# A change to a kernel

A Trainium2 kernel in raw Bass. Each change is traced through the code before it is run; then its result is given, and at the end why.

## The inputs

From the reference program:

~~~python
kernel_name = 'mk_metaformer_d2_conv_nhwc256_8b7306'
~~~

The reference program's inputs, by name, type and shape:

~~~text
x: float32 [8, 32, 32, 256]
L0_conv_Wq: float32 [256, 256]
L0_conv_Wk: float32 [256, 256]
L0_conv_Wv: float32 [256, 256]
L0_conv_Wo: float32 [256, 256]
L0_conv_ln_g: float32 [32]
L0_conv_ln_b: float32 [32]
L0_ffn_W_gat: float32 [256, 16]
L0_ffn_att_src: float32 [4, 4]
L0_ffn_att_dst: float32 [4, 4]
L0_ffn_b_gat: float32 [16]
L0_ffn_ln_gamma: float32 [16]
L0_ffn_ln_beta: float32 [16]
L0_ffn_W1: float32 [4, 256, 512]
L0_ffn_b1: float32 [4, 512]
L0_ffn_W2: float32 [4, 512, 256]
L0_ffn_b2: float32 [4, 256]
L0_ffn_edge_index: int32 [2, 1048576]
L1_conv_rhs: float32 [3, 3, 256, 256]
L1_ffn_W_gat: float32 [256, 16]
L1_ffn_att_src: float32 [4, 4]
L1_ffn_att_dst: float32 [4, 4]
L1_ffn_b_gat: float32 [16]
L1_ffn_ln_gamma: float32 [16]
L1_ffn_ln_beta: float32 [16]
L1_ffn_W1: float32 [4, 256, 512]
L1_ffn_b1: float32 [4, 512]
L1_ffn_W2: float32 [4, 512, 256]
L1_ffn_b2: float32 [4, 256]
L1_ffn_edge_index: int32 [2, 1048576]
~~~

## The kernel

This version passes the check below. Parts that the changes do not touch are left out, as marked.

~~~python
import numpy as np
import concourse.bass as bass
from concourse import mybir
from concourse.alu_op_type import AluOpType as ALU
from contextlib import ExitStack
F32 = mybir.dt.float32
BF16 = mybir.dt.bfloat16
I32 = mybir.dt.int32
U32 = mybir.dt.uint32
ACT = mybir.ActivationFunctionType
AX = mybir.AxisListType
B, N1, N2, C = 8, 32, 32, 256
L = N1 * N2
M = B * L
P = 128
TPB = L // P
NT = M // P
KK = C // P
# ... lines 19 to 77 left out
def attention_layer(nc, x_in, x_out, w, qcos_t, qsin_t, cos_t, sin_t, decay_t, ln_g, ln_b, ident_in, blk_in, sel_in):
    with ExitStack() as ctx:
# ... lines 80 to 82 left out
        def sem(name):
            return semaphores.new("at_" + name)
        decay = sb("decay", [P, H, MROW])
        qcos = sb("qcos", [P, KK, L])
        qsin = sb("qsin", [P, KK, L])
        cos = sb("cos", [P, L])
        sin = sb("sin", [P, L])
        wt = sb("wt", [P, 6, KK, C])
# ... lines 91 to 96 left out
        vsum = sb("vsum", [P, KK * H])
        xt = sb("xt", [P, TPB, C])
        xn = sb("xn", [P, TPB, C])
        g_t = xn[:, :, :].rearrange("p t c -> p (t c)").rearrange("p (k l) -> p k l", k=KK)
        xnT = sb("xnT", [P, KK, L])
        qr = sb("qr", [P, KK, L])
        kr = sb("kr", [P, KK, L])
        v = sb("v", [P, TPB, C])
        o = sb("o", [P, KK, L])
# ... lines 106 to 121 left out
        s_ident, s_wt, s_rot_t, s_small, s_cst, s_cen, s_csum = (
            sem(k) for k in ("ident", "wt", "rot_t", "small", "cst", "cen", "csum"))
        s_decay = [sem("decay0"), sem("decay1")]
        s_ring = [sem(f"ring{i}") for i in range(3)]
        s_x, s_xr, s_out, s_turn, s_go, s_go_p = (sem(k) for k in ("x", "xr", "out", "turn", "go", "go_p"))
        s_st, s_ag, s_ve, s_rstd, s_xn, s_tr = (sem(k) for k in ("st", "ag", "ve", "rstd", "xn", "tr"))
        s_proj, s_rot, s_vps, s_vc = (sem(k) for k in ("proj", "rot", "vps", "vc"))
        s_sc, s_a, s_av, s_den = (sem(k) for k in ("sc", "a", "av", "den"))
        s_o, s_dn, s_sqr, s_pq, s_var, s_rsd, s_bc, s_g, s_op = (
            sem(k) for k in ("o", "dn", "sqr", "pq", "var", "rsd", "bc", "g", "op"))
        pairs = bank_pairs()
        def counting(b, it):
# ... lines 134 to 137 left out
            def free(what, i, back=0):
                n = pairs[b - back, what, i][1]
                return n if it is None else it * (pairs[2, what, i][1] - pairs[1, what, i][1]) + n
            def drained(what, i, back=0):
                return free(what, i, back) + 1
            return at, slot, free, drained, 0 <= b < B, b < B - 1, b >= 1
# ... lines 144 to 147 left out
        def _(sp):
            def rows(ap, b, it):
                start = b * L if it is None else it * L + b * L
                return ap[bass.ds(start, L), :].rearrange("(t p) c -> p t c", p=P)
            def turn(b, it=None):
                at, slot, free, drained, main, head, tail = counting(b, it)
                if tail:
                    for i in range(2):
                        sp.wait_ge(s_ring[slot("op", i)], drained("op", i))
                        sp.sem_inc(s_turn, 1)
                    sp.dma_start(rows(x_out, b - 1, it), xt[:, :, :]).then_inc(s_out, 16)
                    sp.wait_ge(s_out, at(16, 0))
                    sp.sem_inc(s_turn, 1)
                if head:
                    if b == 0:
                        sp.wait_ge(s_xn, TPB)
                    sp.dma_start(xt[:, :, :], rows(x_in, b + 1, it)).then_inc(s_x, 16)
                if main:
                    if head:
                        sp.wait_ge(s_xn, at(TPB, 2 * TPB))
                        sp.sem_inc(s_turn, 1)
# ... lines 169 to 190 left out
        def _(pool):
            def turn(b, it=None):
                at, slot, free, drained, main, head, tail = counting(b, it)
# ... lines 194 to 246 left out
        def _(act):
            def turn(b, it=None):
                at, slot, free, drained, main, head, tail = counting(b, it)
# ... lines 250 to 304 left out
        def _(dve):
            def turn(b, it=None):
                at, slot, free, drained, main, head, tail = counting(b, it)
# ... lines 308 to 349 left out
                def statistics(first, n):
                    if first == 0:
                        dve.wait_ge(s_x, at(16, 32))
# ... lines 353 to 403 left out
            dve.scalar_tensor_tensor(wv, vsum[:, :].unsqueeze(2).to_broadcast([P, KK * H, KD]), -1.0 / KD, wv,
# ... lines 405 to 413 left out
        def _(pe):
            def turn(b, it=None):
                at, slot, free, drained, main, head, tail = counting(b, it)
                def scores(u):
# ... lines 418 to 420 left out
                    for p in range(2):
                        n = 2 * u + p
                        pe.wait_ge(s_ring[slot("s", n)], free("s", n))
# ... lines 424 to 455 left out
                def project(what, hq, i):
                    pe.wait_ge(s_ring[slot(what, i)], free(what, i))
                    for s in range(2):
                        for k in range(KK):
                            ins = pe.matmul(ps[slot(what, i)][:, s, :], wt[:, 2 * (i // 2) + s, k, P * hq:P * hq + P],
                                            xnT[:, k, HALF * (i % 2):HALF * (i % 2) + HALF], start=(k == 0), stop=(k == KK - 1))
                    ins.then_inc(s_proj, 1)
                def values(i):
                    pe.wait_ge(s_ring[slot("v", i)], free("v", i))
                    for r in range(4):
                        t = 4 * i + r
                        for k in range(KK):
                            ins = pe.matmul(ps[slot("v", i)][:, r // 2, C * (r % 2):C * (r % 2) + C], xnT[:, k, P * t:P * t + P],
                                            wt[:, 4, k, :], start=(k == 0), stop=(k == KK - 1))
                    ins.then_inc(s_vps, 1)
                def variance(g, back=0):
                    pe.wait_ge(s_pq, at(NGR, g + 1 - NGR * back))
                    pe.wait_ge(s_ring[slot("var", g)], free("var", g))
                    pe.matmul(ps[slot("var", g)][KD * g:KD * g + KD, 0, :], blk[:, :], pq[:, :], start=True, stop=True,
                              tile_position=(0, KD * g), skip_group_check=True).then_inc(s_var, 1)
                for u in range(NQ):
# ... lines 477 to 490 left out
                    if tail and u == SPREAD:
                        pe.wait_ge(s_rsd, at(2, 0))
                        for i in range(2):
                            pe.wait_ge(s_ring[slot("bc", i)], free("bc", i))
# ... lines 495 to 499 left out
                    if tail and u in OUT:
                        i = OUT[u]
                        pe.wait_ge(s_g, at(2, i - 1))
                        pe.wait_ge(s_ring[slot("op", i)], free("op", i))
                        for r in range(4):
                            t = 4 * i + r
                            for k in range(KK):
                                ins = pe.matmul(ps[slot("op", i)][:, r // 2, C * (r % 2):C * (r % 2) + C],
                                                g_t[:, k, P * t:P * t + P], wt[:, 5, k, :], start=(k == 0), stop=(k == KK - 1))
# ... lines 509 to 511 left out
                    if head and u in TRANS:
                        i = TRANS[u]
                        pe.wait_ge(s_xn, at(TPB, TPB + 4 * i + 4))
                        if b >= 0 or i > 0:
                            pe.wait_ge(s_ring[slot("tr", i)], free("tr", i))
                        for k in range(KK):
# ... lines 518 to 538 left out
def attention_constants():
# ... lines 540 to 551 left out
    qscale = np.repeat(r, KD, axis=0).reshape(KK, P, L).transpose(1, 0, 2)
# ... lines 553 to 562 left out
GH, GE = 4, 4
GF = GH * GE
# ... lines 565 to 584 left out
def edge_lists(nc, tag, edges, iota_in, codes, count, edges_left):
    with ExitStack() as ctx:
# ... lines 587 to 589 left out
        def sem(name):
            return semaphores.new(f"{tag}el_s_{name}")
# ... lines 592 to 622 left out
        s_in, s_vec, s_free, s_tot, s_top, s_zero = (
            sem("iota"), sem("vec"), sem("free"), sem("tot"), sem("top"), sem("zero"))
        s_edges = [sem("edges0"), sem("edges1")]
        s_one, s_hist, s_left, s_loop, s_own, s_all, s_turn = (
            sem(k) for k in ("one", "hist", "left", "loop", "own", "all", "turn_p"))
# ... lines 628 to 631 left out
        def _(sp):
            sp.dma_start(iota[:, :, :], iota_in).then_inc(s_in, 16)
            for c in range(NCH):
                if c >= 2:
                    sp.wait_ge(s_free, c - 1)
# ... lines 637 to 639 left out
        def _(pool):
            pool.memset(zero[:, :], 0.0).then_inc(s_zero, 1)
            pool.wait_ge(s_tot, 1)
            pool.partition_all_reduce(top[:, :], tot[:, :], P, bass.bass_isa.ReduceOp.max).then_inc(s_top, 1)
            pool.wait_ge(s_left, 1)
            n_passes = pool.value_load(passes[0:1, 0:1], min_val=1, max_val=LPASS)
            with pool.Fori(0, n_passes) as i:
                pool.wait_ge(s_own, i + 1)
                pool.sem_inc(s_turn, 1)
                pool.partition_all_reduce(n_all[:, :], n_own[:, :], P, bass.bass_isa.ReduceOp.max).then_inc(s_all, 1)
# ... lines 650 to 665 left out
        def _(dve):
            steps = [0]
            def then(ins):
                steps[0] += 1
                ins.then_inc(s_vec, 1)
                dve.wait_ge(s_vec, steps[0])
            dve.wait_ge(s_in, 16)
            for c in range(NCH):
# ... lines 674 to 695 left out
                dve.nop().then_inc(s_free, 1)
# ... lines 697 to 703 left out
            dve.nop().then_inc(s_left, 1)
            n_rounds = dve.value_load(rounds[0:1, 0:1], min_val=1, max_val=SEG // 8)
            dve.sem_clear(s_vec)
            with dve.Fori(0, n_rounds) as i:
# ... lines 708 to 727 left out
                dve.sem_clear(s_vec)
# ... lines 729 to 735 left out
            dve.sem_clear(s_vec)
            with dve.Fori(0, n_passes) as i:
# ... lines 738 to 755 left out
                dve.sem_clear(s_vec)
                with dve.Fori(0, n) as j:
                    steps[0] = 0
                    then(dve.max(m8[:, :], picked[:, :]))
                    then(dve.tensor_copy(codes[:, bass.ds((base + j) * 8, 8)], m8[:, :].bitcast(I32)))
                    then(dve.match_replace(picked[:, :], m8[:, :], picked[:, :], 0.0))
                    dve.sem_clear(s_vec)
                steps[0] = 0
                then(dve.tensor_tensor(edges_left[:, :], edges_left[:, :], blocks[:, :], ALU.add))
                dve.sem_clear(s_vec)
GTOK = 1024
NGT = M // GTOK
def edge_messages(nc, tag, x_in, tT, hs_rows, slots, found, codes, count, edges_left, state, w_gat, att_src, att_dst,
                  ident_in, first_in, above_in, part_in):
    with ExitStack() as ctx:
# ... lines 771 to 773 left out
        def sem(name):
            return semaphores.new(f"{tag}em_s_{name}")
# ... lines 776 to 781 left out
        wg = sb("wg", [P, KK, GF])
# ... lines 783 to 786 left out
        xnT = sb("xnT", [P, 2, KK, L])
# ... lines 788 to 854 left out
        s_const, s_none, s_mem, s_vec, s_turn, s_go, s_pgo = (sem(k) for k in ("const", "none", "mem", "vec", "turn", "go", "pgo"))
        s_x = [sem("x0"), sem("x1")]
        s_tT = [sem("tT0"), sem("tT1")]
        s_hs = [sem("hs0"), sem("hs1")]
        s_ve, s_sd, s_xn, s_tr, s_xnT, s_h, s_hsb, s_rows, s_last = (
            sem(k) for k in ("ve", "sd", "xn", "tr", "xnT", "h", "hsb", "rows", "last"))
        s_nums, s_nwin, s_zero, s_scat, s_tab, s_src, s_rout, s_row, s_found, s_end, s_again = (
            sem(k) for k in ("nums", "nwin", "zero", "scat", "tab", "src", "rout", "row", "found", "end", "again"))
        s_e0, s_p0, s_xm, s_xe, s_ym, s_ye, s_m, s_next = (sem(k) for k in ("e0", "p0", "xm", "xe", "ym", "ye", "m", "next"))
        s_scatter = [sem(f"scat{k}") for k in range(FLIGHT)]
        s_gat = [sem(f"gat{k}") for k in range(FLIGHT)]
        s_fnd = [sem(f"fnd{k}") for k in range(16)]
        HALFG = NGT // 2
        def exchange_semaphores(k):
            return {n: sem(f"{k}_{n}") for n in ("list", "one", "sel", "base", "rank", "to")}
# ... lines 870 to 872 left out
        def _(sp):
# ... lines 874 to 884 left out
            with sp.Fori(0, HALFG) as i:
                for s in range(2):
                    sp.wait_ge(s_xn, i * (2 * TPB) + (s * TPB + TPB))
                    sp.sem_inc(s_turn, 1)
                    sp.dma_start(xt[:, s, :, :], x_in[bass.ds(i * (2 * L) + s * L, L), :]
                                 .rearrange("(t p) c -> p t c", p=P)).then_inc(s_x[s], 16)
# ... lines 891 to 894 left out
            with sp.Fori(0, n) as m:
                sp.wait_ge(s_scat, m + 1)
                sp.sem_inc(s_turn, 1)
                sp.dma_start(raw[:, :], slots.rearrange("(p j) -> p j", j=JT)).then_inc(s_tab, 16)
                sp.wait_ge(s_tab, m * 16 + 16)
                sp.sem_inc(s_turn, 1)
                sp.dma_start(slots.rearrange("(p j) -> p j", j=JT), zeros[:, :]).then_inc(s_zero, 16)
                sp.wait_ge(s_rout, m + 1)
                sp.sem_inc(s_turn, 1)
# ... lines 904 to 906 left out
            sp.sem_inc(s_turn, 1)
        @block.gpsimd
        def _(pool):
            def scatter(x, n, earlier):
                pool.sem_inc(x["list"], 1)
                with pool.Fori(0, n) as i:
                    for q in range(JT // IDX):
                        pool.wait_ge(x["to"], i * (JT // IDX) + (q + 1))
                        pool.sem_inc(s_pgo, 1)
                        for j in range(IDX * q, IDX * q + IDX):
# ... lines 917 to 919 left out
                            pool.indirect_dma_start(slots.rearrange("(n c) -> n c", c=1),
                                                    bass.IndirectOffsetOnAxis(ap=to[:, j:j + 1].bitcast(U32), axis=0),
# ... lines 922 to 940 left out
            with pool.Fori(0, n) as m:
                pool.wait_ge(s_src, m + 1)
                pool.sem_inc(s_pgo, 1)
                for j in range(JT):
# ... lines 945 to 947 left out
                    pool.indirect_dma_start(g[:, j, :], None, hs_rows[:, :],
                                            bass.IndirectOffsetOnAxis(ap=i_src[:, j:j + 1].bitcast(U32), axis=0)).then_inc(s_gat[j % FLIGHT], 16)
                pool.wait_ge(s_found, m * 16 + 16)
                pool.sem_inc(s_pgo, 1)
                for c in range(NT):
# ... lines 953 to 955 left out
                    pool.indirect_dma_start(res[:, c, :], None, found[:, :],
                                            bass.IndirectOffsetOnAxis(ap=i_row[:, c:c + 1].bitcast(U32), axis=0)).then_inc(s_fnd[c % 16], 16)
# ... lines 958 to 968 left out
        def _(pe):
# ... lines 970 to 994 left out
            with pe.Fori(0, HALFG) as i:
                for s in range(2):
                    for t in range(TPB // 2):
                        pe.wait_ge(s_xn, i * (2 * TPB) + (2 * TPB + s * TPB + 2 * t + 2))
                        pe.wait_ge(s_xnT, i * 8 + (4 * s + t + 1))
                        for k in range(KK):
# ... lines 1001 to 1006 left out
                    for t in range(TPB):
                        for k in range(KK):
                            ins = pe.matmul(ps_h[s][:, t, :], xnT[:, s, k, P * t:P * t + P], wg[:, k, :],
                                            start=(k == 0), stop=(k == KK - 1))
# ... lines 1011 to 1013 left out
            with pe.Fori(0, n) as m:
                pe.wait_ge(s_next, m + 1)
                pe.sem_inc(s_turn, 1)
# ... lines 1017 to 1020 left out
                pe.sem_inc(s_turn, 1)
        @block.scalar
        def _(act):
# ... lines 1024 to 1026 left out
            with act.Fori(0, HALFG) as i:
                for s in range(2):
                    act.wait_ge(s_ve, i * 2 + (s + 1))
                    act.activation(sd[:, :], ve[:, :], ACT.Sqrt).then_inc(s_sd, 1)
                    for t in range(TPB // 2):
                        act.wait_ge(s_tr, i * 8 + (8 + 4 * s + t + 1))
                        act.activation(xnT[:, s, :, 2 * P * t:2 * P * t + 2 * P],
                                       ps[t % 2][:, :].rearrange("p (k c) -> p k c", k=KK), ACT.Copy).then_inc(s_xnT, 1)
                    act.wait_ge(s_xnT, i * 8 + (4 * s + 6))
                    act.dma_start(tT[bass.ds(i * 2 + s, 1), :, :, :].rearrange("a p k l -> p (a k l)"),
                                  xnT[:, s, :, :].rearrange("p k l -> p (k l)")).then_inc(s_tT[s], 16)
                    act.wait_ge(s_hsb, i * 2 + (s + 3))
                    act.dma_start(hs_rows[bass.ds(i * (2 * L) + s * L, L), :].rearrange("(t p) c -> p t c", p=P),
                                  hs[:, bass.ds(i * (2 * TPB) + s * TPB, TPB), :]).then_inc(s_hs[s], 16)
# ... lines 1041 to 1058 left out
        def _(dve):
            steps = [0]
            def then(ins):
                steps[0] += 1
                ins.then_inc(s_vec, 1)
                dve.wait_ge(s_vec, steps[0])
            def restart():
                dve.sem_clear(s_vec)
# ... lines 1067 to 1071 left out
            def places(x, n):
                then(dve.memset(base[:, :], 0.0))
                dve.nop().then_inc(x["base"], 1)
                restart()
                with dve.Fori(0, n) as i:
                    dve.wait_ge(x["list"], i + 1)
                    dve.sem_inc(s_go, 1)
                    then(dve.tensor_copy(list_part[:, :], codes[:, bass.ds(i * JT, JT)]))
# ... lines 1080 to 1117 left out
            dve.nop().then_inc(s_nums, 1)
# ... lines 1119 to 1123 left out
            dve.nop().then_inc(s_nwin, 1)
            restart()
            with dve.Fori(0, HALFG) as i:
                steps[0] = 0
                for s in range(2):
                    dve.wait_ge(s_x[s], i * 16 + 16)
# ... lines 1130 to 1144 left out
                    tiles = bass.ds(i * (2 * TPB) + s * TPB, TPB)
# ... lines 1146 to 1151 left out
                dve.sem_clear(s_vec)
# ... lines 1153 to 1184 left out
            dve.sem_clear(s_vec)
            with dve.Fori(0, n) as m:
# ... lines 1187 to 1242 left out
                dve.nop().then_inc(s_rout, 1)
# ... lines 1244 to 1248 left out
                dve.nop().then_inc(s_next, 1)
# ... lines 1250 to 1271 left out
                dve.sem_clear(s_vec)
# ... lines 1273 to 1275 left out
def expert_gates(nc, tag, state, gates, b_gat, ln_g, ln_b):
    with ExitStack() as ctx:
# ... lines 1278 to 1280 left out
        def sem(name):
            return semaphores.new(f"{tag}eg_s_{name}")
# ... lines 1283 to 1286 left out
        vec = sb("vec", [P, 3, GF])
# ... lines 1288 to 1298 left out
        s_in, s_vec, s_var, s_rstd, s_dif, s_ex = (sem(k) for k in ("in", "vec", "var", "rstd", "dif", "ex"))
        s_turn = sem("turn")
        block = ctx.enter_context(nc.Block())
        @block.sync
        def _(sp):
            for k, v_ in enumerate((b_gat, ln_g, ln_b)):
                sp.dma_start(vec[:, k, :], v_.to_broadcast([P, GF])).then_inc(s_in, 16)
# ... lines 1306 to 1309 left out
        @block.gpsimd
        def _(pool):
            pool.memset(nhalf[:, :], -0.5).then_inc(s_in, 1)
            pool.wait_ge(s_in, 16 * 3 + 1)
            pool.wait_ge(s_var, 1)
            pool.tensor_tensor(rstd[:, :], var[:, :], nhalf[:, :], ALU.pow).then_inc(s_rstd, 1)
        @block.vector
        def _(dve):
            steps = [0]
            def then(ins):
                steps[0] += 1
                ins.then_inc(s_vec, 1)
                dve.wait_ge(s_vec, steps[0])
            def over(a, n):
                return a.unsqueeze(2).to_broadcast([P, NT, n])
            dve.wait_ge(s_in, 16 * 3 + 1)
            then(dve.tensor_scalar(den, den, 1e-16, None, ALU.add))
            then(dve.reciprocal(t4[:, :, :], den))
            for h in range(GH):
                then(dve.tensor_tensor(acc[:, :, GE * h:GE * h + GE], state[:, :, GH + GE * h:GH + GE * h + GE],
                                       t4[:, :, h:h + 1].to_broadcast([P, NT, GE]), ALU.mult))
            then(dve.tensor_tensor(acc[:, :, :], acc[:, :, :], vec[:, 0:1, :].to_broadcast([P, NT, GF]), ALU.add))
            then(dve.tensor_reduce(mean[:, :], acc[:, :, :], AX.X, ALU.add))
            then(dve.tensor_scalar(mean[:, :], mean[:, :], 1.0 / GF, None, ALU.mult))
            then(dve.tensor_tensor(acc[:, :, :], acc[:, :, :], over(mean[:, :], GF), ALU.subtract))
            then(dve.tensor_tensor(t16[:, :, :], acc[:, :, :], acc[:, :, :], ALU.mult))
            then(dve.tensor_reduce(var[:, :], t16[:, :, :], AX.X, ALU.add))
            then(dve.tensor_scalar(var[:, :], var[:, :], 1.0 / GF, 1e-5, ALU.mult, ALU.add))
            dve.nop().then_inc(s_var, 1)
            dve.wait_ge(s_rstd, 1)
            then(dve.tensor_tensor(acc[:, :, :], acc[:, :, :], over(rstd[:, :], GF), ALU.mult))
            then(dve.tensor_tensor(acc[:, :, :], acc[:, :, :], vec[:, 1:2, :].to_broadcast([P, NT, GF]), ALU.mult))
            then(dve.tensor_tensor(acc[:, :, :], acc[:, :, :], vec[:, 2:3, :].to_broadcast([P, NT, GF]), ALU.add))
            then(dve.tensor_reduce(s[:, :, :], acc[:, :, :].rearrange("p t (h e) -> p t e h", e=GE), AX.X, ALU.add))
            then(dve.tensor_scalar(s[:, :, :], s[:, :, :], 1.0 / GH, None, ALU.mult))
            for e in range(GE):
                for f in range(GE):
                    if f == e:
                        continue
                    op = ALU.is_ge if f < e else ALU.is_gt
                    first = f == (1 if e == 0 else 0)
                    then(dve.tensor_tensor(b1[:, :], s[:, :, f], s[:, :, e], op))
                    if first:
                        then(dve.tensor_copy(beats[:, :, e], b1[:, :]))
                    else:
                        then(dve.tensor_tensor(beats[:, :, e], beats[:, :, e], b1[:, :], ALU.add))
            then(dve.tensor_scalar(is1[:, :, :], beats[:, :, :], 0.0, None, ALU.is_equal))
            then(dve.tensor_scalar(is2[:, :, :], beats[:, :, :], 1.0, None, ALU.is_equal))
            then(dve.tensor_tensor(t4[:, :, :], is1[:, :, :], s[:, :, :], ALU.mult))
            then(dve.tensor_reduce(top[:, :], t4[:, :, :], AX.X, ALU.add))
            then(dve.tensor_tensor(t4[:, :, :], is2[:, :, :], s[:, :, :], ALU.mult))
            then(dve.tensor_reduce(second[:, :], t4[:, :, :], AX.X, ALU.add))
            then(dve.tensor_tensor(w1[:, :], second[:, :], top[:, :], ALU.subtract))
            dve.nop().then_inc(s_dif, 1)
            dve.wait_ge(s_ex, 1)
            then(dve.tensor_scalar(b1[:, :], w2[:, :], 1.0, None, ALU.add))
            then(dve.reciprocal(w1[:, :], b1[:, :]))
            then(dve.tensor_tensor(b2[:, :], w2[:, :], w1[:, :], ALU.mult))
            then(dve.tensor_tensor(is1[:, :, :], is1[:, :, :], over(w1[:, :], GE), ALU.mult))
            then(dve.tensor_tensor(is2[:, :, :], is2[:, :, :], over(b2[:, :], GE), ALU.mult))
            then(dve.tensor_tensor(gates[:, :, :], is1[:, :, :], is2[:, :, :], ALU.add))
MT = 512
MTT = MT // P
HID = 512
MB = HID // P
def experts(nc, tag, x_in, x_out, tT, gates, w1_in, b1_in, w2_in, b2_in):
    with ExitStack() as ctx:
        def sb(name, shape, dt=F32):
            return ctx.enter_context(nc.sbuf_tensor(f"{tag}ex_{name}", shape, dt))
        semaphores = Semaphores(nc, ctx)
        def sem(name):
            return semaphores.new(f"{tag}ex_s_{name}")
        w1 = sb("w1", [P, GE, KK, HID])
        w2 = sb("w2", [P, GE, MB, C])
        b1 = sb("b1", [P, GE, MB])
        b2 = sb("b2", [P, GE, C])
        tt = sb("tt", [P, 2, KK, MT])
        xt = sb("xt", [P, 2, MTT, C])
        g4 = sb("g4", [P, 2, MTT, GE])
        hid = sb("hid", [P, 2, MB, MT])
# ... lines 1390 to 1398 stand in the diff
        block = ctx.enter_context(nc.Block())
        @block.sync
        def _(sp):
            sp.dma_start(w1[:, :, :, :], w1_in).then_inc(s_const, 16)
            sp.dma_start(w2[:, :, :, :], w2_in).then_inc(s_const, 16)
            sp.dma_start(b1[:, :, :], b1_in).then_inc(s_const, 16)
            for e in range(GE):
# ... lines 1406 to 1417 stand in the diff
            with pe.Fori(0, NS // 2) as i:
# ... lines 1419 to 1434 stand in the diff
                        for r in range(2):
                            t = 2 * q + r
                            for m in range(MB):
                                ins = pe.matmul(ps2[bank][:, r, :], hid[:, n % 2, m, P * t:P * t + P], w2[:, e, m, :],
                                                start=(m == 0), stop=(m == MB - 1))
                        ins.then_inc(s_down, 1)
                for n in range(2 * GE):
                    up(n)
                    if n:
                        down(n - 1)
                down(2 * GE - 1)
# ... lines 1446 to 1452 stand in the diff
                    for m in range(MB):
                        act.wait_ge(s_up, i * (2 * UP) + (n * MB + m + 1))
                        act.activation(hid[:, n % 2, m, :], ps1[m][:, :], ACT.Gelu,
                                       bias=b1[:, n % GE, m:m + 1]).then_inc(s_act, 1)
        @block.gpsimd
        def _(pool):
            pool.sem_inc(s_down, 3)
            with pool.Fori(0, NS // 2) as i:
                for s in range(2):
# ... lines 1462 to 1481 stand in the diff
                    for e in range(GE):
                        for t in range(MTT):
                            ins = dve.scalar_tensor_tensor(xt[:, s, t, :], b2[:, e, :], g4[:, s, t, e:e + 1],
                                                           xt[:, s, t, :], ALU.mult, ALU.add)
                        ins.then_inc(s_vec, 1)
                        done += 1
                        dve.wait_ge(s_vec, done)
                    for e in range(GE):
                        n = s * GE + e
                        for q in range(2):
                            dve.wait_ge(s_down, i * (2 * DN) + (3 + 2 * n + q + 1))
                            if e > 0:
                                dve.wait_ge(s_add, i * (2 * DN) + (4 + 2 * n + q - 1))
                            for r in range(2):
                                t = 2 * q + r
                                ins = dve.scalar_tensor_tensor(xt[:, s, t, :], ps2[(2 * n + q) % 4][:, r, :],
                                                               g4[:, s, t, e:e + 1], xt[:, s, t, :], ALU.mult, ALU.add)
                            ins.then_inc(s_add, 1)
                dve.sem_clear(s_vec)
ROUND = 12582912.0
QMAX = 127.0
TAPS = 9
PADR = N1 + 2
def conv_layer(nc, x_in, x_out, rhs_in, ident_in):
    with ExitStack() as ctx:
        def sb(name, shape, dt=F32):
            return ctx.enter_context(nc.sbuf_tensor(f"cv_{name}", shape, dt))
        semaphores = Semaphores(nc, ctx)
        def sem(name):
            return semaphores.new(f"cv_s_{name}")
        ident = sb("ident", [P, P])
        identb = sb("identb", [P, P], BF16)
        w = sb("w", [P, KK, TAPS, C])
        qw = sb("qw", [P, KK, TAPS, C], BF16)
        wmax = sb("wmax", [P, C])
        wall = sb("wall", [P, C])
        s_rhs = sb("s_rhs", [P, C])
        r_rhs = sb("r_rhs", [P, C])
        xt = sb("xt", [P, 2, TPB, C])
        xn = sb("xn", [P, TPB, C])
        q = sb("q", [P, 2, TPB, C], BF16)
        pad = sb("pad", [P, 2, KK, 3, PADR, N2], BF16)
        y = sb("y", [P, 2, C])
        stats = sb("stats", [P, TPB, 6])
        mv = sb("mv", [P, TPB, 2])
        ve = sb("ve", [P, TPB])
        nhalf = sb("nhalf", [P, TPB])
        rstd = sb("rstd", [P, TPB])
        amax = sb("amax", [P, 1])
        aall = sb("aall", [P, 1])
        s_lhs = sb("s_lhs", [P, 2])
        r_lhs = sb("r_lhs", [P, 2])
        ps_t = [ctx.enter_context(nc.psum_tensor(f"cv_pt{i}", [P, KK, P], BF16)) for i in range(2)]
        ps_o = [ctx.enter_context(nc.psum_tensor(f"cv_po{i}", [P, C], F32)) for i in range(4)]
        s_const, s_mem, s_wm, s_wa, s_w, s_vec = (sem(k) for k in ("const", "mem", "wm", "wa", "w", "vec"))
        s_x = [sem("x0"), sem("x1")]
        s_out = [sem("out0"), sem("out1")]
        s_ve, s_rstd, s_am, s_aa, s_q, s_tr, s_pad, s_o, s_y, s_free = (
            sem(k) for k in ("ve", "rstd", "am", "aa", "q", "tr", "pad", "o", "y", "free"))
        NB = B // 2
        s_turn = sem("turn")
        block = ctx.enter_context(nc.Block())
        @block.sync
        def _(sp):
            sp.dma_start(ident[:, :], ident_in).then_inc(s_const, 16)
            sp.dma_start(w[:, :, :, :], rhs_in).then_inc(s_const, 16)
            with sp.Fori(0, NB) as i:
                for s in range(2):
                    sp.wait_ge(s_free, i * 2 + (s + 1))
                    sp.sem_inc(s_turn, 1)
                    sp.dma_start(xt[:, s, :, :], x_in[bass.ds(i * (2 * L) + s * L, L), :]
                                 .rearrange("(t p) c -> p t c", p=P)).then_inc(s_x[s], 16)
        @block.gpsimd
        def _(pool):
            pool.memset(nhalf[:, :], -0.5)
            pool.memset(pad[:, :, :, :, :, :], 0.0).then_inc(s_mem, 1)
            pool.wait_ge(s_mem, 1)
            pool.wait_ge(s_wm, 1)
            pool.partition_all_reduce(wall[:, :], wmax[:, :], P, bass.bass_isa.ReduceOp.max).then_inc(s_wa, 1)
            pool.sem_inc(s_free, 2)
            with pool.Fori(0, NB) as i:
                for s in range(2):
# ... lines 1564 to 1567 left out
                    pool.partition_all_reduce(aall[:, :], amax[:, :], P, bass.bass_isa.ReduceOp.max).then_inc(s_aa, 1)
        @block.scalar
        def _(act):
            act.wait_ge(s_mem, 1)
            with act.Fori(0, NB) as i:
# ... lines 1573 to 1584 left out
                for s in range(2):
                    act.wait_ge(s_y, i * (2 * TPB) + (4 + s * TPB + TPB))
                    act.dma_start(x_out[bass.ds(i * (2 * L) + s * L, L), :].rearrange("(t p) c -> p t c", p=P),
                                  xt[:, s, :, :]).then_inc(s_out[s], 16)
                for s in range(2):
                    act.wait_ge(s_out[s], i * 16 + 16)
                    act.sem_inc(s_free, 1)
# ... lines 1592 to 1594 left out
        def _(dve):
            steps = [0]
            def then(ins):
                steps[0] += 1
                ins.then_inc(s_vec, 1)
                dve.wait_ge(s_vec, steps[0])
# ... lines 1601 to 1608 left out
            for k in range(KK):
# ... lines 1610 to 1614 left out
            dve.nop().then_inc(s_w, 1)
            dve.sem_clear(s_vec)
            dve.sem_inc(s_o, 2 * TPB)
            with dve.Fori(0, NB) as i:
                steps[0] = 0
                def prepare(s):
                    dve.wait_ge(s_x[s], i * 16 + 16)
# ... lines 1622 to 1640 left out
                    dve.nop().then_inc(s_q, 1)
# ... lines 1642 to 1652 left out
                dve.sem_clear(s_vec)
        @block.tensor
        def _(pe):
# ... lines 1656 to 1658 left out
            with pe.Fori(0, NB) as i:
                for s in range(2):
                    pe.wait_ge(s_q, i * 2 + (s + 1))
                    for t in range(TPB):
                        n = s * TPB + t
                        pe.wait_ge(s_pad, i * (2 * TPB) + (n + 1))
                        for k in range(KK):
                            ins = pe.transpose(ps_t[t % 2][:, k, :], q[:, s, t, P * k:P * k + P], identb[:, :])
                        ins.then_inc(s_tr, 1)
                for s in range(2):
                    pe.wait_ge(s_pad, i * (2 * TPB) + (2 + s * TPB + TPB))
                    for t in range(TPB):
                        n = s * TPB + t
                        pe.wait_ge(s_y, i * (2 * TPB) + (n + 1))
                        for a in range(KK * TAPS):
                            k, tap = a // TAPS, a % TAPS
                            dy, dx = tap // 3, tap % 3
                            ins = pe.matmul(ps_o[t % 4][:, :], pad[:, s, k, dx, 4 * t + dy:4 * t + dy + 4, :].rearrange("p r c -> p (r c)"),
                                            qw[:, k, tap, :], start=(a == 0), stop=(a == KK * TAPS - 1))
                        ins.then_inc(s_o, 1)
def build(nc, a, out):
    def dram(name, shape):
        return nc.dram_tensor(name, shape, F32).ap()
    x1, x2, x3 = (dram(n, (M, C)) for n in ("x1", "x2", "x3"))
    tT = dram("tT", (NGT, P, KK, GTOK))
# ... lines 1684 to 1686 left out
    def gated_experts(layer, x_in, x_out):
# ... lines 1688 to 1690 left out
        with ExitStack() as ctx:
# ... lines 1692 to 1695 left out
            with ExitStack() as inner:
# ... lines 1697 to 1700 left out
                edge_messages(nc, tag, x_in, tT, hs_rows, slots, found, codes, count, left, state, w["w_gat"], w["att_src"],
                              w["att_dst"], a["ident"], a["first"], a["above"], (a["part"], a["iota_row"]))
            expert_gates(nc, tag, state, gates, w["b_gat"], w["ln_gamma"], w["ln_beta"])
            experts(nc, tag, x_in, x_out, tT, gates, w["w1"], w["b1"], w["w2"], w["b2"])
    attention_layer(nc, a["x"], x1, a["w_att"], a["qcos"], a["qsin"], a["cos"], a["sin"], a["decay"], a["ln_g"], a["ln_b"],
                    a["ident"], a["blk"], a["sel"])
    gated_experts(0, x1, x2)
    conv_layer(nc, x2, x3, a["rhs"], a["ident"])
    gated_experts(1, x3, out)
def kernel(**inputs):
# ... lines 1711 to 1719 left out
    arrays = {
# ... lines 1721 to 1730 left out
        "rhs": np.ascontiguousarray(inputs["L1_conv_rhs"].reshape(TAPS, KK, P, C).transpose(2, 1, 0, 3)),
    }
    for layer in range(2):
# ... lines 1734 to 1737 left out
        arrays[t + "b1"] = np.ascontiguousarray(inputs[f + "b1"].reshape(GE, MB, P).transpose(2, 0, 1))
# ... lines 1739 to 1748 left out
~~~

## The check

Each version is built for the chip and then run in the instruction-level simulator with its race detector on. The run must end, and the outputs must be finite and agree with the reference within bounds. A version can fail by a data race, a semaphore race, a deadlock, NaN or inf, wrong values, a read of memory that it has not written, or a refusal by the build. The simulator fills memory that was never written with NaN and refuses most reads of bytes that still belong to an earlier tile.

## Change 1, to the kernel above

~~~diff
--- before.py
+++ after.py
@@ -1390,9 +1390,11 @@
         ps1 = [ctx.enter_context(nc.psum_tensor(f"{tag}ex_p{i}", [P, MT], F32)) for i in range(4)]
         ps2 = [ctx.enter_context(nc.psum_tensor(f"{tag}ex_q{i}", [P, 2, C], F32)) for i in range(4)]
         s_const = sem("const")
+        s_x = [sem("x0"), sem("x1")]
         s_t = [sem("t0"), sem("t1")]
+        s_free = [sem("free0"), sem("free1")]
         s_out = [sem("out0"), sem("out1")]
-        s_up, s_act, s_down, s_add, s_vec, s_free = (sem(k) for k in ("up", "act", "down", "add", "vec", "free"))
+        s_up, s_act, s_down, s_add, s_vec = (sem(k) for k in ("up", "act", "down", "add", "vec"))
         NS = M // MT
         UP, DN = GE * MB, GE * 2
         s_turn = sem("turn")
@@ -1406,12 +1408,14 @@
                 sp.dma_start(b2[:, e, :], b2_in[e:e + 1, :].to_broadcast([P, C])).then_inc(s_const, 16)
             with sp.Fori(0, NS // 2) as i:
                 for s in range(2):
-                    sp.wait_ge(s_free, i * 2 + (s + 1))
+                    sp.wait_ge(s_act, i * (2 * UP) + (MB + (s + 1) * UP))
+                    sp.sem_inc(s_turn, 1)
+                    sp.dma_start(tt[:, s, :, :].rearrange("p k l -> p (k l)").rearrange("p (k l) -> p k l", k=KK),
+                                 tT[bass.ds(i, 1), :, :, MT * s:MT * s + MT].rearrange("a p k l -> p (a k) l")).then_inc(s_t[s], 16)
+                    sp.wait_ge(s_free[s], i + 1)
                     sp.sem_inc(s_turn, 1)
                     sp.dma_start(xt[:, s, :, :], x_in[bass.ds(i * (2 * MT) + s * MT, MT), :]
-                                 .rearrange("(t p) c -> p t c", p=P)).then_inc(s_t[s], 16)
-                    sp.dma_start(tt[:, s, :, :].rearrange("p k l -> p (k l)").rearrange("p (k l) -> p k l", k=KK),
-                                 tT[bass.ds(i, 1), :, :, MT * s:MT * s + MT].rearrange("a p k l -> p (a k) l")).then_inc(s_t[s], 16)
+                                 .rearrange("(t p) c -> p t c", p=P)).then_inc(s_x[s], 16)
         @block.tensor
         def _(pe):
             pe.wait_ge(s_const, 16 * (3 + GE))
@@ -1419,16 +1423,16 @@
                 def up(n):
                     s, e = n // GE, n % GE
                     if e == 0:
-                        pe.wait_ge(s_t[s], i * 32 + 32)
+                        pe.wait_ge(s_t[s], i * 16 + 16)
                     for m in range(MB):
-                        pe.wait_ge(s_act, i * (2 * UP) + (n * MB + m + 1))
+                        pe.wait_ge(s_act, i * (2 * UP) + (2 * UP + n * MB + m + 1))
                         for k in range(KK):
                             ins = pe.matmul(ps1[m][:, :], w1[:, e, k, P * m:P * m + P], tt[:, s, k, :],
                                             start=(k == 0), stop=(k == KK - 1))
                         ins.then_inc(s_up, 1)
                 def down(n):
                     e = n % GE
-                    pe.wait_ge(s_act, i * (2 * UP) + (n * MB + 2 * MB))
+                    pe.wait_ge(s_act, i * (2 * UP) + (2 * UP + n * MB + 2 * MB))
                     for q in range(2):
                         pe.wait_ge(s_add, i * (2 * DN) + (2 * n + q + 1))
                         bank = (2 * n + q) % 4
@@ -1446,7 +1450,7 @@
         @block.scalar
         def _(act):
             act.wait_ge(s_const, 16 * (3 + GE))
-            act.sem_inc(s_act, MB)
+            act.sem_inc(s_act, MB + 2 * UP)
             with act.Fori(0, NS // 2) as i:
                 for n in range(2 * GE):
                     act.wait_ge(s_down, i * (2 * DN) + (2 * n + 1))
@@ -1462,20 +1466,20 @@
                     pool.wait_ge(s_add, i * (2 * DN) + (4 + s * DN + DN))
                     pool.dma_start(x_out[bass.ds(i * (2 * MT) + s * MT, MT), :].rearrange("(t p) c -> p t c", p=P),
                                    xt[:, s, :, :]).then_inc(s_out[s], 16)
-                for s in range(2):
                     pool.wait_ge(s_out[s], i * 16 + 16)
-                    pool.sem_inc(s_free, 1)
+                    pool.sem_inc(s_free[s], 1)
             for s in range(2):
                 pool.wait_ge(s_out[s], 16 * (NS // 2))
         @block.vector
         def _(dve):
             dve.wait_ge(s_const, 16 * (3 + GE))
             dve.sem_inc(s_add, 4)
-            dve.sem_inc(s_free, 2)
+            for s in range(2):
+                dve.sem_inc(s_free[s], 1)
             with dve.Fori(0, NS // 2) as i:
                 done = 0
                 for s in range(2):
-                    dve.wait_ge(s_t[s], i * 32 + 32)
+                    dve.wait_ge(s_x[s], i * 16 + 16)
                     dve.tensor_copy(g4[:, s, :, :], gates[:, bass.ds(i * (2 * MTT) + s * MTT, MTT), :]).then_inc(s_vec, 1)
                     done += 1
                     dve.wait_ge(s_vec, done)
~~~

### Trace

1. The hunks, in order.
 - Semaphores: adds `s_x[0..1]`, turns `s_free` into a pair, and drops the single "free".
 - SP loop: the `tt` load comes first and is gated on `s_act`. The `xt` load is gated on `s_free[s]` and now counts into `s_x[s]`.
 - PE: the `s_t` threshold goes from 32 to 16 per trip. Both `s_act` thresholds gain `2 * UP`.
 - ACT: the `s_act` preset goes from `MB` to `MB + 2 * UP`.
 - Pool: the `s_out` wait and the `s_free[s]` increment move into the store's `for s` loop.
 - DVE: presets each `s_free[s]` by 1 and waits on `s_x[s]` instead of `s_t[s]`.

2. Constants. MT = 512 and M = 8192, so NS = 16 and each loop makes 8 trips. GE = MB = 4, so UP = 16 and DN = 8. The `n` loops run 0..7, giving 2*UP = 32 gelus, 32 up groups, 16 down groups and 16 adds per trip. No buffer shape changes. The semaphore count rises by three to 15 in this block, while the attention block already creates more than 40. The new names x0, x1, free0 and free1 clash with none in the list. Every printed use of `s_free` in `experts` is now indexed: SP, Pool and DVE. No lines of `experts` are left out.

3. The `s_act` shift. The preset is 36 and each gelu adds 1. PE `up(0)`, i=0, waits for `32 + m + 1`, that is 33..36, all met by the preset. `up(1)` with m=0 waits for 37, the first gelu, which is the reader that frees `ps1[0]`. `down(0)` waits for 32 + 8 = 40, so four gelus have filled `hid[:, 0]`. At i=1, `up(0)` with m=0 waits for 32 + 33 = 65, the 29th gelu of trip 0 (n=7, m=0), the last reader of `ps1[0]`. At i=7, `down(7)` waits for 224 + 32 + 28 + 8 = 292, and the total is 36 + 256 = 292. Both PE thresholds moved by exactly the amount of the preset.

4. Does SP overwrite `tt` while PE reads it? SP waits for `i * (2 * UP) + (MB + (s + 1) * UP)`.
 - i=0: 20 and 36, both met by the preset; the slots are unused then.
 - i=1, s=0: 52 = 36 + 16, the 16th gelu (n=3, m=3). That gelu waited for `s_up` at 16, so all groups of `up(0)`..`up(3)` are done, the only readers of `tt[:, 0]`. The increment sits on the last matmul of each k pair, and the Trainium skill's TensorE page says matmuls start and complete in program order, so the k=0 read is covered too.
 - i=1, s=1: 68 = 36 + 32, which covers `up(4)`..`up(7)`, the readers of `tt[:, 1]`.
 - i=7: 244 and 260, each being the same point of trip 6.
 The gelu itself also has to complete before its count. The write-after-read closes on the `s_up` wait followed by the gelu's `then_inc(s_act, 1)`.

5. Does PE read `tt` before it lands? `s_t[s]` now receives one DMA of 16 per trip, and PE waits for `i * 16 + 16`. A DMA-engine warning applies: two DMAs in flight on one semaphore can satisfy a wait early with partial counts. The next DMA on `s_t[0]` is issued only after `s_act` reaches 52, which follows PE's wait at 16 through `up`, `s_up` and the gelu. So only one is in flight per semaphore, and each wait is ordered before the following increment. The old pair of loads sharing `s_t[s]` is gone, so 16 is the right count.

6. `xt` load and its consumers. The load counts into `s_x[s]`, and DVE waits for `i * 16 + 16` before it copies the gates or touches `xt`. PE never reads `xt`, and DVE never reads `tt`, so splitting the semaphore removes no needed wait. The next load of `xt[:, s]` needs `s_free[s]` at i + 1. For i=1, s=0 that is 2: DVE's preset plus Pool's increment after `s_out[0]` reached 16. Pool stored after `s_add` reached 4 + 8 = 12, all eight adds of slot 0. For s=1 it stored after 20, all sixteen. So the adds, the store's read and the reload are in a chain, and the same chain orders DVE's `s_x[s]` wait before the next increment of `s_x[s]`.

7. `g4` lost an indirect ordering; does the copy still follow its readers? Formerly DVE's wait came after both slots had been stored. At i=1, s=0 the `tensor_copy` into `g4[:, 0]` now follows `s_x[0]` at 32, which follows `s_free[0]` at 2 and so `s_add` at 12. All slot-0 readers of `g4` and `xt` are complete by then: the b2 additions end with an `s_vec` wait, and the down adds are covered by 12. Slot 1 is separated by index and has the same chain through 20. The `s_vec` clear and its counting are unaltered.

8. Semaphore races on `s_free[s]`, which DVE and Pool both increment. Could Pool's increment satisfy SP's first wait at 1 in place of the preset? Pool's first comes after the store, after the adds, after `s_x[s]`, after SP's load, which follows that first wait. The preset also precedes every add on DVE. In later trips the wait at i + 1 needs the previous trip's Pool increment, and the next one depends on the load issued after the wait. Only ACT raises `s_act`, so SP as a second waiter just compares against a rising count, and nothing clears it in the loop. `s_out[s]` is waited for before that slot's next store, since Pool now waits directly behind each one.

9. Deadlock. SP issues all seven constant loads before its first `s_act` wait, and ACT's preset needs only those loads. In trip 0 SP passes 20, 1, 36 and 1 on presets alone, so both slots load without any compute. In trip 1 SP blocks on 52, then `s_free[0]` at 2, then 68, then `s_free[1]` at 2, all of which depend on trip 0 alone. Those needs finish because trip 0 has both inputs. Could Pool, blocked on `s_out[0]`, starve something? That store needs no later instruction, and slot 1's adds do not wait for Pool. `s_down` is preset before the Pool loop. The same dependence holds for each later trip, so no cycle appears.

10. Remaining places. The `ps2` waits (`s_add`) and `hid` waits (`s_down`) are untouched, and neither depended on the removed `s_t` count. The DMA shapes, slices and issuing queues are the old ones: `tT` is indexed 0..7 over NGT = 8, and `MT * s` reaches 1024 = GTOK. `s_turn` is only incremented. Pool's final waits at 128 match eight stores of 16.

11. Forecast: no fault was found. The riskiest new access is the early `tt` reload, released by ACT's count while `xt` is still in use. It closes on `sp.wait_ge(s_act, i * (2 * UP) + (MB + (s + 1) * UP))`, which at 52 and 68 names exactly the gelus behind each slot's last matmul. The version should end with unchanged arithmetic and pass.

Verdict before the run: it passes the check (chance of passing: 94 in 100).

### Result

The version passed the check. It also gave the right result on a Trainium2 chip.

## Why change 1 passed

A near version failed with a data race:

~~~text
RaceCondition: Single-core race (core 0)
WRITE(l0ex_tt) without proper synchronization with prior op READ(l0ex_tt) which is PE instruction #6645, but this WRITE is only synchronized with PE instructions through #6622. The current op is SDMA packets on HWDGE queue of SP (qSPDynamicHW) engines 0,1,2,3,4,5,6,7,8,9,10,11,12,13,14,15 (#95 on engine 0).
Prior Instruction I-12285 :  PE Matmult wait:S[l0ex_s_act]>=R[PE_tmp_12282] out=[dt.float32@l0ex_p3_set:[[512, 128], [1, 512]]] in=[dt.float32@l0ex_tt_set:[[2048, 128], [1, 512]], dt.float32@l0ex_w1_set+3456:[[4096, 128], [1, 128]]] start_tensor_calc=True stop_tensor_calc=False tile_size=(128, 128) tile_position=(0, 0) 
[cut]
~~~

From that version to this one (the hunks that bear on the fault; 2 others are left out):

~~~diff
--- before.py
+++ after.py
@@ -1409,5 +1409,5 @@
             with sp.Fori(0, NS // 2) as i:
                 for s in range(2):
-                    sp.wait_ge(s_used, i * 2 + (s + 1))
+                    sp.wait_ge(s_act, i * (2 * UP) + (MB + (s + 1) * UP))
                     sp.sem_inc(s_turn, 1)
                     sp.dma_start(tt[:, s, :, :].rearrange("p k l -> p (k l)").rearrange("p (k l) -> p k l", k=KK),
@@ -1420,5 +1420,4 @@
         def _(pe):
             pe.wait_ge(s_const, 16 * (3 + GE))
-            pe.sem_inc(s_used, 2)
             with pe.Fori(0, NS // 2) as i:
                 def up(n):
@@ -1427,14 +1426,12 @@
                         pe.wait_ge(s_t[s], i * 16 + 16)
                     for m in range(MB):
-                        pe.wait_ge(s_act, i * (2 * UP) + (n * MB + m + 1))
+                        pe.wait_ge(s_act, i * (2 * UP) + (2 * UP + n * MB + m + 1))
                         for k in range(KK):
                             ins = pe.matmul(ps1[m][:, :], w1[:, e, k, P * m:P * m + P], tt[:, s, k, :],
                                             start=(k == 0), stop=(k == KK - 1))
                         ins.then_inc(s_up, 1)
-                    if e == GE - 1:
-                        pe.nop().then_inc(s_used, 1)
                 def down(n):
                     e = n % GE
-                    pe.wait_ge(s_act, i * (2 * UP) + (n * MB + 2 * MB))
+                    pe.wait_ge(s_act, i * (2 * UP) + (2 * UP + n * MB + 2 * MB))
                     for q in range(2):
                         pe.wait_ge(s_add, i * (2 * DN) + (2 * n + q + 1))
~~~

The easiest place to break was the new early reload of `tt[:, s]`, issued while other work of the trip still runs. It holds because SP waits on `sp.wait_ge(s_act, i * (2 * UP) + (MB + (s + 1) * UP))`. At i=1 that is 52 for slot 0: the preset 36 plus 16 gelus. Each gelu first waited for `s_up`, which sits on the last matmul of its group, so the count proves that `up(0)`..`up(3)` completed. For slot 1, 68 proves `up(4)`..`up(7)`.

The near version gated the same load on `s_used`, raised by `pe.nop().then_inc(s_used, 1)` after the last group of a slot. The Trainium skill's PSUM page says that a nop is a sequencer instruction whose increment can fire while the matmul is in flight, so it is no completion signal. The message fits: the write to `l0ex_tt` is ordered with PE only through #6622, while the read is #6645, a matmul into `l0ex_p3` with `stop_tensor_calc=False`, the k=0 matmul of an m=3 group. The operands name the group: the `w1` offset 3456 is 3 * 1024 + 3 * 128, so e = 3, k = 0 and m = 3, and `l0ex_tt` at offset 0 is slot 0. So it belongs to `up(3)`, the last group of slot 0, and the nop comes right after that group's k=1 matmul. The rule comes from the skill page, and the message shows the missing order.

The trace in hindsight. The forecast was right. Step 4 decided it: the `tt` reload follows a gelu that follows the last matmul's increment. Recounted: 20, 36, 52, 68, 244 and 260 hold, as do 292 in step 3 and 12 and 20 in step 6.

Step 9's seven constant loads hold as 3 + GE = 7. Two details are loose, and neither changes a conclusion. In step 10, `MT * s` reaches only 512; the slice end `MT * s + MT` is what reaches 1024 = GTOK. In step 7, the old reload of slot 0 came after slot 1's store was issued, not after it had finished. None rested on left-out lines.

The result settles, for the simulator, step 7's lost ordering of `g4` and step 8's two incrementers of `s_free[s]`. The chip run gave the right result too.

To carry over. When a reload of a matmul operand is moved earlier, check that its wait rests on an increment attached to the last matmul, to a later one or to a PE drain after it, or on an instruction that waited for it, and not on a PE nop issued after it with no such wait or drain between.
